# A change to a kernel

A Trainium2 kernel in Tile. Each change is traced through the code before it is run; then its result is given, and at the end why.

## The inputs

The reference program's inputs, by name, type and shape:

~~~text
x: float32 [4, 512, 128, 64]
L0_conv_ln_attn_g: float32 [8192]
L0_conv_ln_attn_b: float32 [8192]
L0_conv_ln_freq_g: float32 [8192]
L0_conv_ln_freq_b: float32 [8192]
L0_conv_ln_time_g: float32 [8192]
L0_conv_ln_time_b: float32 [8192]
L0_conv_Wk: float32 [8192, 64]
L0_conv_Wv: float32 [8192, 64]
L0_conv_Wr: float32 [8192, 64]
L0_conv_Wo: float32 [64, 8192]
L0_conv_w_decay: float32 [64]
L0_conv_freq_W: float32 [64, 64, 3]
L0_conv_freq_b: float32 [64]
L0_conv_time_W: float32 [8192, 1, 3]
L0_conv_time_b: float32 [8192]
L0_conv_time_ln_g: float32 [8192]
L0_conv_time_ln_b: float32 [8192]
L0_conv_ffn_W1: float32 [64, 256]
L0_conv_ffn_b1: float32 [256]
L0_conv_ffn_W2: float32 [256, 64]
L0_conv_ffn_b2: float32 [64]
L1_conv_w_real: float32 [64, 128, 128]
L1_conv_w_imag: float32 [64, 128, 128]
~~~

## The kernel

This version passes the check below.

~~~python
from contextlib import ExitStack
import numpy as np
import concourse.bass as bass
import concourse.tile as tile
from concourse import mybir
from concourse.masks import make_identity
from concourse._compat import with_exitstack
F32 = mybir.dt.float32
AF = mybir.ActivationFunctionType
ALU = mybir.AluOpType
PSUM = bass.MemoryType.PSUM
DRAM = bass.MemoryType.DRAM
P = 128
T = 512
NF = 128
H = 64
D = NF * H
NCH = D // P
SL = 512
NS = D // SL
NPR = NCH // 2
NT = T // P
S = 64
FF = 4 * H
M = 128
KMA = 25
HALO = KMA // 2
MODES = np.concatenate([np.arange(0, M, 2), np.arange(1, M, 2)])
EPS = 1e-5
G1, B1, G2, B2, G3, B3, TB, G4, B4, W0, W1, W2 = range(12)
NAMES = ["one", "a0", "a1", "a2"] + [f"a{k}a{l}" for k in range(3) for l in range(3)]
NAMES += ["ta0", "ta1", "ta2", "f0a0", "f1a0", "f1a1"]
XW = {n: i for i, n in enumerate(NAMES)}
NX = len(NAMES)
NW = NX + 7
NV = 12
NR = 9
def wanted(k):
    r = [0, 32, XW[f"a{k}"], XW[f"ta{k}"]] + [XW[f"a{k}a{l}"] for l in range(3)] + [33 + k]
    r.append((64, 65, None)[k])
    r.append((96, None, None)[k])
    r.append((XW["f0a0"], None, None)[k])
    r.append((XW["f1a0"], XW["f1a1"], None)[k])
    return r
@with_exitstack
def conv_seq_kernel(
    ctx: ExitStack,
    tc: tile.TileContext,
    x: bass.AP,
    xt: bass.AP,
    vecs: bass.AP,
    wkvr: bass.AP,
    wo: bass.AP,
    wdec: bass.AP,
    wconv: bass.AP,
    fbias: bass.AP,
    w1: bass.AP,
    fb1: bass.AP,
    w2: bass.AP,
    fb2: bass.AP,
    wri: bass.AP,
    dft: bass.AP,
    dfte: bass.AP,
    idft: bass.AP,
    avg: bass.AP,
    avgh: bass.AP,
    out: bass.AP,
):
    B = x.shape[0]
    dram = ctx.enter_context(tc.tile_pool(name="dram", bufs=1, space=DRAM))
    x4 = [dram.tile([T, D], F32, tag=f"x4_{b}", name=f"x4_{b}") for b in range(B)]
    layer0(tc, dram, x, xt, vecs, wkvr, wo, wdec, wconv, fbias, w1, fb1, w2, fb2, x4)
    layer1(tc, x4, wri, dft, dfte, idft, avg, avgh, out)
@with_exitstack
def layer0(ctx, tc, dram, x, xt, vecs, wkvr, wo, wdec, wconv, fbias, w1, fb1, w2, fb2, x4):
    nc = tc.nc
    B = x.shape[0]
    x2d = [dram.tile([NCH, P, T], F32, tag=f"x2_{b}", name=f"x2_{b}") for b in range(B)]
    wqd = dram.tile([NCH, P, 4 * S], F32, tag="wqd", name="wqd")
    rowd = dram.tile([NR, NCH, P], F32, tag="rowd", name="rowd")
    const = ctx.enter_context(tc.tile_pool(name="const", bufs=1))
    fr = ctx.enter_context(tc.tile_pool(name="fr", bufs=3))
    bk = ctx.enter_context(tc.tile_pool(name="bk", bufs=2))
    rowp = ctx.enter_context(tc.tile_pool(name="rowp", bufs=1))
    tiny = ctx.enter_context(tc.tile_pool(name="tiny", bufs=2))
    ps_a = ctx.enter_context(tc.tile_pool(name="ps_a", bufs=1, space=PSUM))
    ps_c = ctx.enter_context(tc.tile_pool(name="ps_c", bufs=1, space=PSUM))
    ps_s = ctx.enter_context(tc.tile_pool(name="ps_s", bufs=1, space=PSUM))
    ps_m = ctx.enter_context(tc.tile_pool(name="ps_m", bufs=1, space=PSUM))
    ps_p = ctx.enter_context(tc.tile_pool(name="ps_p", bufs=1, space=PSUM))
    def two(pool, tag):
        return pool.tile([P, 2, SL], F32, tag=tag, name=tag)
    ident = const.tile([P, P], F32, name="ident")
    make_identity(nc, ident)
    mhalf = const.tile([P, NT], F32, name="mhalf")
    nc.gpsimd.memset(mhalf, -0.5)
    mhalf3 = const.tile([P, 3, NT], F32, name="mhalf3")
    nc.gpsimd.memset(mhalf3, -0.5)
    onesd = const.tile([P, 1], F32, name="onesd")
    nc.gpsimd.memset(onesd, 1.0 / D)
    def load(name, src):
        t = const.tile(list(src.shape), F32, name=name)
        nc.scalar.dma_start(t, src)
        return t
    vec = load("vec", vecs)
    wc_sb = load("wc_sb", wconv)
    dec = load("dec", wdec)
    fb_sb = load("fb_sb", fbias)
    wo_sb = load("wo_sb", wo)
    w1_sb = load("w1_sb", w1)
    fb1_sb = load("fb1_sb", fb1)
    w2_sb = load("w2_sb", w2)
    fb2_sb = load("fb2_sb", fb2)
    sel = const.tile([P, 2, 2, S], F32, name="sel")
    for k in range(2):
        for i in range(2):
            nc.vector.tensor_copy(sel[:, k, i, :], ident[:, k * S : (k + 1) * S])
    nc.scalar.activation(dec, dec, AF.Exp)
    nc.scalar.activation(dec, dec, AF.Exp, scale=-1.0)
    decb = const.tile([P, T], F32, name="decb")
    nc.vector.tensor_copy(decb, dec.to_broadcast([P, T]))
    cb = const.tile([P, NCH], F32, name="cb")
    cg = tiny.tile([P, NCH], F32, tag="t0", name="cg", bufs=3)
    pc = two(ps_c, "c")
    for k, v in ((0, B2), (1, G2)):
        o = pc[:, k, :]
        nc.tensor.matmul(o[:, 0:NCH], lhsT=wc_sb[:, 0:P], rhs=vec[:, v, :], start=True, stop=True)
        nc.tensor.matmul(
            o[0:H, 1:NCH], lhsT=wc_sb[H:P, P:], rhs=vec[H:P, v, 0 : NCH - 1], start=False, stop=True,
            skip_group_check=True,
        )
        nc.tensor.matmul(
            o[H:P, 0 : NCH - 1], lhsT=wc_sb[0:H, P:], rhs=vec[0:H, v, 1:NCH], start=False, stop=True,
            skip_group_check=True,
        )
    nc.vector.tensor_scalar(cb, pc[:, 0, 0:NCH], fb_sb, None, ALU.add)
    nc.vector.tensor_scalar_mul(cg, pc[:, 1, 0:NCH], -1.0)
    rows_sb = const.tile([P, NCH // 4, P], F32, name="rows_sb")
    nc.gpsimd.memset(rows_sb, 0.0)
    def to_rows(n, src):
        pg = two(ps_a, "a")
        nc.tensor.transpose(pg[0:NCH, 0, 0:P], src, ident)
        t = tiny.tile([NCH, P], F32, tag="turned", name="turned", bufs=1)
        nc.vector.tensor_copy(t, pg[0:NCH, 0, 0:P])
        nc.scalar.dma_start(rowd[n], t)
    to_rows(8, cg)
    tau = const.tile([P, NCH], F32, name="tau")
    fix = const.tile([P, 2, NCH], F32, name="fix")
    t0 = tiny.tile([P, NCH], F32, tag="t0", name="t0", bufs=3)
    t1 = tiny.tile([P, NCH], F32, tag="t0", name="t1", bufs=3)
    nc.vector.tensor_tensor(t0, vec[:, W0, :], vec[:, B3, :], ALU.mult)
    nc.vector.tensor_tensor(t1, vec[:, W1, :], vec[:, B3, :], ALU.mult)
    nc.vector.tensor_tensor(t1, t1, t0, ALU.add)
    nc.vector.tensor_scalar_mul(fix[:, 0, :], t1, -1.0)
    nc.vector.tensor_scalar_mul(fix[:, 1, :], t0, -1.0)
    nc.vector.tensor_tensor(tau, vec[:, W2, :], vec[:, B3, :], ALU.mult)
    nc.vector.tensor_tensor(tau, tau, t1, ALU.add)
    nc.vector.tensor_tensor(tau, tau, vec[:, TB, :], ALU.add)
    for k in (W0, W1, W2):
        nc.vector.tensor_tensor(vec[:, k, :], vec[:, k, :], vec[:, G3, :], ALU.mult)
    taps = [vec[:, k, :] for k in (W2, W1, W0)]
    sw = const.tile([P, NCH, NW], F32, name="sw")
    def weight(n, a, b=None):
        if b is None:
            nc.vector.tensor_copy(sw[:, :, n], a)
        else:
            nc.vector.tensor_tensor(sw[:, :, n], a, b, ALU.mult)
    nc.gpsimd.memset(sw[:, :, XW["one"] : XW["one"] + 1], 1.0)
    nc.gpsimd.memset(sw[:, :, NX : NX + 1], 1.0)
    for k in range(3):
        weight(XW[f"a{k}"], taps[k])
        weight(XW[f"ta{k}"], taps[k], tau)
        for l in range(3):
            weight(XW[f"a{k}a{l}"], taps[k], taps[l])
        weight(NX + 1 + k, taps[k], taps[k])
    weight(XW["f0a0"], taps[0], fix[:, 0, :])
    weight(XW["f1a0"], taps[0], fix[:, 1, :])
    weight(XW["f1a1"], taps[1], fix[:, 1, :])
    weight(NX + 4, taps[0], taps[1])
    weight(NX + 5, taps[1], taps[2])
    weight(NX + 6, taps[0], taps[2])
    cw = tiny.tile([P, NCH, 8], F32, tag="cw", name="cw", bufs=1)
    nc.vector.tensor_copy(cw[:, :, 0], tau)
    nc.vector.tensor_tensor(cw[:, :, 1], tau, tau, ALU.mult)
    for k in range(2):
        nc.vector.tensor_copy(cw[:, :, 2 + k], fix[:, k, :])
        nc.vector.tensor_tensor(cw[:, :, 4 + k], fix[:, k, :], tau, ALU.mult)
        nc.vector.tensor_tensor(cw[:, :, 6 + k], fix[:, k, :], fix[:, k, :], ALU.mult)
    pc = two(ps_c, "c")
    for c in range(NCH):
        at = dict(start=c == 0, stop=c == NCH - 1)
        nc.tensor.matmul(pc[:, 0, 0:NX], lhsT=onesd.to_broadcast([P, P]), rhs=sw[:, c, 0:NX], **at)
        nc.tensor.matmul(pc[:, 1, 0:8], lhsT=onesd.to_broadcast([P, P]), rhs=cw[:, c, :], **at)
    cx = const.tile([P, NX], F32, name="cx")
    cc = const.tile([P, 8], F32, name="cc")
    nc.vector.tensor_copy(cx, pc[:, 0, 0:NX])
    nc.vector.tensor_copy(cc, pc[:, 1, 0:8])
    taps4 = const.tile([P, 3, NCH], F32, name="taps4")
    for k in range(3):
        nc.vector.tensor_tensor(taps4[:, k, :], taps[k], vec[:, G4, :], ALU.mult)
        to_rows(k, taps4[:, k, :])
    to_rows(3, vec[:, G4, :])
    for n, src in ((4, tau), (6, fix[:, 0, :]), (7, fix[:, 1, :])):
        t0 = tiny.tile([P, NCH], F32, tag="t0", name="t0", bufs=3)
        nc.vector.tensor_tensor(t0, src, vec[:, G4, :], ALU.mult)
        to_rows(n, t0)
    to_rows(5, vec[:, B4, :])
    rowd4 = rowd.rearrange("r (i q) p -> r i q p", q=4)
    for q in range(4):
        nc.scalar.dma_start(rows_sb[32 * q : 32 * q + NR, :, :], rowd4[:, :, q, :])
    first_two = ident[:, 0:2]
    row8 = const.tile([P, 1], F32, name="row8")
    nc.vector.tensor_tensor(row8, ident[:, 8:9], ident[:, 40:41], ALU.add)
    for n in (72, 104):
        nc.vector.tensor_tensor(row8, row8, ident[:, n : n + 1], ALU.add)
    picks = const.tile([P, 3, NV], F32, name="picks")
    nc.gpsimd.memset(picks, 0.0)
    for k in range(3):
        for n, row in enumerate(wanted(k)):
            if row is not None:
                nc.vector.tensor_scalar_mul(picks[:, k, n : n + 1], ident[:, row : row + 1], 1.0 / D)
    s_sb = const.tile([P, SL + 2], F32, name="s_sb")
    nc.gpsimd.memset(s_sb, 0.0)
    prods = [const.tile([P, 2, SL], F32, name=f"prod{k}") for k in range(2)]
    for t in prods:
        nc.gpsimd.memset(t[:, :, 0:2], 0.0)
    sums = {}
    def rsqrt(rs, var, half=mhalf):
        nc.gpsimd.tensor_scalar(rs, var, EPS, None, ALU.add)
        nc.gpsimd.tensor_tensor(rs, rs, half, ALU.pow)
    def small(name, n):
        return tiny.tile([P, n], F32, tag=name, name=name, bufs=1)
    def cols(name):
        return tiny.tile([P, NT], F32, tag=name, name=name)
    def spread(ps, col):
        for t in range(NT):
            nc.tensor.matmul(
                ps[:, t * P : (t + 1) * P], lhsT=col[:, t : t + 1].to_broadcast([P, P]), rhs=ident,
                start=True, stop=True,
            )
    def add_up(st, i, streams, first, last):
        for j in range(2):
            n = 0
            for q, (src, m) in enumerate(zip(streams, (NX, 4, 2, 1))):
                nc.tensor.matmul(
                    st[32 * q : 32 * q + m, :], lhsT=sw[:, 2 * i + j, n : n + m], rhs=src[:, j, :],
                    start=first and j == 0, stop=last and j == 1,
                )
                n += m
    def finish(b, st):
        for q, m in enumerate((NX, 4, 2, 1)):
            nc.scalar.copy(s_sb[32 * q : 32 * q + m, 2:], st[32 * q : 32 * q + m, :])
        pv = two(ps_c, "c")
        for k in range(3):
            for t in range(NT):
                n = (k * NT + t) * NV
                nc.tensor.matmul(
                    pv[:, 0, n : n + NV], lhsT=s_sb[:, t * P + 2 - k : t * P + 2 - k + P],
                    rhs=picks[:, k, :], start=True, stop=True,
                )
        v = small("v", 3 * NT * NV)
        nc.vector.tensor_copy(v, pv[:, 0, 0 : 3 * NT * NV])
        yield CHAIN
        v = v.rearrange("p (k t n) -> p k t n", k=3, t=NT)
        def quad(name):
            return small(name, 3 * NT).rearrange("p (k t) -> p k t", k=3)
        def tt(out, a, b, op=ALU.mult):
            nc.vector.tensor_tensor(out, a, b, op)
        def at_k(c):
            return c.unsqueeze(2).to_broadcast([P, 3, NT])
        def of_all(r):
            return r.unsqueeze(1).to_broadcast([P, 3, NT])
        rs, m, q, u, e = quad("rs3"), quad("m3"), quad("q3"), quad("u3"), quad("e3")
        var = quad("var3")
        tt(var, v[:, :, :, 0], v[:, :, :, 0])
        tt(var, v[:, :, :, 1], var, ALU.subtract)
        rsqrt(rs, var, mhalf3)
        tt(m, v[:, :, :, 0], rs)
        ca = cx[:, XW["a0"] : XW["a0"] + 3]
        tt(q, rs, v[:, :, :, 2])
        tt(u, m, at_k(ca))
        tt(q, q, u, ALU.subtract)
        mean = cols("mean4")
        tt(mean, q[:, 0, :], q[:, 1, :], ALU.add)
        nc.vector.scalar_tensor_tensor(mean, q[:, 2, :], cc[:, 0:1], mean, ALU.add, ALU.add)
        tt(e, rs, v[:, :, :, 7])
        for l in range(3):
            tt(q, of_all(m[:, l, :]), v[:, :, :, 4 + l])
            tt(u, v[:, :, :, 3] if l == 0 else u, q, ALU.subtract)
        nc.vector.scalar_tensor_tensor(e, u, 2.0, e, ALU.mult, ALU.add)
        tt(e, e, rs)
        ct = cx[:, XW["ta0"] : XW["ta0"] + 3]
        nc.vector.tensor_scalar_mul(u, at_k(ct), -2.0)
        for l in range(3):
            cl = cx[:, XW["a0a0"] + l : XW["a0a0"] + 9 : 3]
            tt(q, of_all(m[:, l, :]), at_k(cl))
            tt(u, u, q, ALU.add)
        tt(u, u, m)
        tt(e, e, u, ALU.add)
        tt(q[:, 0:2, :], rs[:, 0:2, :], rs[:, 1:3, :])
        tt(q[:, 0:2, :], q[:, 0:2, :], v[:, 0:2, :, 8])
        tt(q[:, 2, :], rs[:, 0, :], rs[:, 2, :])
        tt(q[:, 2, :], q[:, 2, :], v[:, 0, :, 9])
        nc.vector.scalar_tensor_tensor(e, q, 2.0, e, ALU.mult, ALU.add)
        square = cols("square4")
        tt(square, e[:, 0, :], e[:, 1, :], ALU.add)
        nc.vector.scalar_tensor_tensor(square, e[:, 2, :], cc[:, 1:2], square, ALU.add, ALU.add)
        for k in range(2):
            d = small("d", 1)
            nc.vector.tensor_copy(d, cc[:, 4 + k : 5 + k])
            for l in range(k + 1):
                n = XW[f"f{k}a{l}"]
                f = small("f", 1)
                tt(f, m[:, l, 0:1], cx[:, n : n + 1])
                tt(d, d, f, ALU.subtract)
                tt(f, rs[:, l, 0:1], v[:, l, 0, 10 + k : 11 + k])
                tt(d, d, f, ALU.add)
            nc.vector.scalar_tensor_tensor(d, d, 2.0, cc[:, 6 + k : 7 + k], ALU.mult, ALU.add)
            for dst, what in ((square, d), (mean, cc[:, 2 + k : 3 + k])):
                nc.vector.scalar_tensor_tensor(
                    dst[:, 0:1], what, first_two[:, k : k + 1], dst[:, 0:1], ALU.mult, ALU.add
                )
        rs4, mrs4 = moments(mean, square, 4)
        r = small("r", NT * 8).rearrange("p (t n) -> p t n", n=8)
        for k in range(3):
            nc.vector.scalar_tensor_tensor(r[:, :, k], m[:, k, :], -1.0, rs4, ALU.mult, ALU.mult)
        nc.vector.tensor_scalar_mul(r[:, :, 3], mrs4, -1.0)
        nc.vector.tensor_copy(r[:, :, 4], rs4)
        nc.gpsimd.memset(r[:, :, 5:6], 1.0)
        nc.gpsimd.memset(r[:, :, 6:8], 0.0)
        tt(r[:, 0, 6:8], first_two, rs4[:, 0:1].to_broadcast([P, 2]))
        r4 = small("r4", NT * P).rearrange("p (t q n) -> p t q n", t=NT, q=4)
        nc.gpsimd.memset(r4, 0.0)
        for q4 in range(4):
            nc.vector.tensor_copy(r4[:, :, q4, 0:8], r)
        yield CHAIN
        pr = two(ps_c, "c")
        for t in range(NT):
            nc.tensor.matmul(
                pr[:, 0, t * P : (t + 1) * P], lhsT=r4[:, t, :, :].rearrange("p q n -> p (q n)"),
                rhs=ident, start=True, stop=True,
            )
        rrow = rowp.tile([P, SL], F32, tag="rrow", name="rrow", bufs=2)
        nc.scalar.copy(rrow, pr[:, 0, :])
        carried[b] = *rows(lambda: two(ps_c, "c"), rs[:, 0, :], rs4, "rm3", 2), rrow
    def moments(mean, square, tag):
        var, rs, mrs = cols(f"var{tag}"), cols(f"rs{tag}"), cols(f"mrs{tag}")
        nc.vector.tensor_tensor(var, mean, mean, ALU.mult)
        nc.vector.tensor_tensor(var, square, var, ALU.subtract)
        rsqrt(rs, var)
        nc.vector.tensor_tensor(mrs, mean, rs, ALU.mult)
        return rs, mrs
    def rows(ps, a, b, names, bufs=1):
        pb = ps()
        spread(pb[:, 0, :], a)
        spread(pb[:, 1, :], b)
        both = rowp.tile([P, 2, SL], F32, tag=names, name=names, bufs=bufs)
        nc.scalar.copy(both, pb)
        return both[:, 0, :], both[:, 1, :]
    def pair_of(row):
        return row.unsqueeze(1).to_broadcast([P, 2, SL])
    def front(b):
        def load_x(i):
            xp = two(fr, "xp")
            nc.sync.dma_start(xp, xt[b, 2 * i : 2 * i + 2].rearrange("c p t -> p c t"))
            return xp
        pa = two(ps_a, "a")
        stt = rowp.tile([P, NT, NS, 6], F32, tag="stt", name="stt")
        if b == 0:
            psum_w = two(ps_m, "m")
            psum_q = ps_p.tile([P, SL], F32, tag="p", name="psum_q")
        for i in range(NPR):
            first, last = i == 0, i == NPR - 1
            wq = fr.tile([P, 2, 4 * S + 1], F32, tag="wq", name="wq", bufs=2)
            src = wkvr if b == 0 else wqd
            nc.sync.dma_start(wq[:, :, 0 : 4 * S], src[2 * i : 2 * i + 2].rearrange("c p s -> p c s"))
            xp = load_x(i)
            if b == 0:
                nc.gpsimd.memset(wq[:, :, 4 * S :], 1.0)
                for j in range(2):
                    c = 2 * i + j
                    at = dict(start=c == 0, stop=c == NCH - 1)
                    w = wq[:, j, :]
                    nc.tensor.matmul(psum_w[:, 0, 0:2], lhsT=w[:, 0:P], rhs=vec[:, G1 : B1 + 1, c], **at)
                    nc.tensor.matmul(psum_w[0:S, 1, 0:2], lhsT=w[:, P : P + S], rhs=vec[:, G1 : B1 + 1, c], **at)
                    nc.tensor.matmul(psum_q[S:P, 0 : S + 1], lhsT=w[:, P + S : P + 2 * S], rhs=w[:, P + S :], **at)
                    nc.vector.tensor_scalar_mul(w[:, 0 : 3 * S], w[:, 0 : 3 * S], vec[:, G1, c : c + 1])
                nc.gpsimd.dma_start(wqd[2 * i : 2 * i + 2].rearrange("c p s -> p c s"), wq[:, :, 0 : 4 * S])
            s, h = i // 2, i % 2 * 2
            xk = fr.tile([P, 2, SL], F32, tag="xk", name="xk", bufs=2)
            nc.sync.dma_start(
                xk, x[b, h * P : (h + 2) * P, s * SL : (s + 1) * SL].rearrange("(t p) d -> p t d", p=P)
            )
            for t in range(2):
                nc.vector.bn_stats(stt[:, h + t, s, :], xk[:, t, :])
            for j in range(2):
                for k in range(2):
                    nc.tensor.matmul(
                        pa[:, k, :], lhsT=wq[:, j, k * P : (k + 1) * P], rhs=xp[:, j, :],
                        start=first and j == 0, stop=last and j == 1,
                    )
                yield 1.72
        kvrg = fr.tile([P, 2, SL], F32, tag="z", name="kvrg")
        nc.scalar.copy(kvrg, pa)
        mv = tiny.tile([P, NT, 2], F32, tag="mv", name="mv")
        for t in range(NT):
            nc.vector.bn_aggr(mv[:, t, :], stt[:, t, :, :])
        rs, sq = cols("rs1"), cols("sq1")
        mean = cols("mean1")
        nc.vector.tensor_copy(mean, mv[:, :, 0])
        nc.vector.tensor_tensor(sq, mean, mean, ALU.mult)
        nc.vector.tensor_tensor(sq, sq, mv[:, :, 1], ALU.add)
        var = cols("var1")
        nc.vector.tensor_copy(var, mv[:, :, 1])
        rsqrt(rs, var)
        if b == 0:
            w_sb = const.tile([P, 2, 2], F32, name="w_sb")
            nc.vector.tensor_copy(w_sb[:, 0, :], psum_w[:, 0, 0:2])
            nc.vector.tensor_copy(w_sb[0:S, 1, :], psum_w[0:S, 1, 0:2])
            pw = two(ps_c, "c")
            for q, (k, n) in enumerate(((0, P), (1, P), (0, S))):
                nc.tensor.matmul(
                    pw[:, 0, 2 * q : 2 * q + 2], lhsT=sel[0:n, k, :, :].rearrange("p i s -> p (i s)"),
                    rhs=w_sb[0:n, q // 2, :], start=True, stop=True,
                )
            gw = sums["gw"] = const.tile([P, 3], F32, name="gw")
            bw = sums["bw"] = const.tile([P, 3], F32, name="bw")
            pw3 = pw[:, 0, 0:6].rearrange("p (q k) -> p q k", k=2)
            nc.vector.tensor_scalar_mul(gw, pw3[:, :, 0], -1.0)
            nc.vector.tensor_copy(bw, pw3[:, :, 1])
            qo = sums["qo"] = const.tile([P, S + 1], F32, name="qo")
            nc.vector.tensor_copy(qo[S:P, 0:S], psum_q[S:P, 0:S])
            nc.vector.tensor_scalar_mul(qo[S:P, S:], psum_q[S:P, S : S + 1], 1.0 / D)
        gw, bw, qo = sums["gw"], sums["bw"], sums["qo"]
        rb, mb = rows(lambda: two(ps_c, "c"), rs, mean, "rm")
        yield CHAIN
        pk = two(ps_a, "a")
        for k in range(2):
            nc.tensor.matmul(
                pk[:, k, :], lhsT=sel[:, k, :, :].rearrange("p i s -> p (i s)"), rhs=kvrg[:, 0, :],
                start=True, stop=True,
            )
        kv = fr.tile([P, 2, SL], F32, tag="x1", name="kv")
        for k in range(2):
            nc.vector.scalar_tensor_tensor(kv[:, k, :], mb, gw[:, k : k + 1], pk[:, k, :], ALU.mult, ALU.add)
            nc.vector.tensor_tensor(kv[:, k, :], kv[:, k, :], rb, ALU.mult)
        pr = two(ps_a, "a")
        nc.tensor.matmul(
            pr[:, 0, :], lhsT=sel[0:S, 0, :, :].rearrange("p i s -> p (i s)"), rhs=kvrg[0:S, 1, :],
            start=True, stop=True,
        )
        nc.vector.tensor_scalar(kv[:, 1, :], kv[:, 1, :], bw[:, 1:2], None, ALU.add)
        nc.vector.scalar_tensor_tensor(kv[:, 0, :], kv[:, 0, :], bw[:, 0:1], kv[:, 1, :], ALU.add, ALU.mult)
        yield CHAIN
        state = rowp.tile([P, SL], F32, tag="state", name="state")
        nc.vector.tensor_tensor_scan(state, decb, kv[:, 0, :], 0.0, ALU.mult, ALU.add)
        rg = rowp.tile([P, SL], F32, tag="rg", name="rg")
        nc.vector.scalar_tensor_tensor(rg, mb, gw[:, 2:3], pr[:, 0, :], ALU.mult, ALU.add)
        nc.vector.tensor_tensor(rg, rg, rb, ALU.mult)
        nc.scalar.activation(rg, rg, AF.Sigmoid, bias=bw[:, 2:3])
        rst = rowp.tile([P, SL], F32, tag="rst", name="rst")
        nc.vector.tensor_tensor(rst, rg, state, ALU.mult)
        yield CHAIN
        pq = two(ps_c, "c")
        nc.tensor.matmul(pq[S:P, 0, :], lhsT=qo[S:P, 0:S], rhs=rst[S:P, :], start=True, stop=True)
        hs = rowp.tile([P, SL], F32, tag="rg", name="hs")
        nc.vector.scalar_tensor_tensor(hs[S:P, :], kvrg[S:P, 1, :], 2.0, pq[S:P, 0, :], ALU.mult, ALU.add)
        nc.vector.tensor_tensor(hs[S:P, :], hs[S:P, :], rst[S:P, :], ALU.mult)
        pe = two(ps_a, "a")
        for t in range(NT):
            tt = slice(t * P, (t + 1) * P)
            nc.tensor.matmul(pe[:, 0, t : t + 1], lhsT=rst[S:P, tt], rhs=qo[S:P, S:], start=True, stop=True)
            nc.tensor.matmul(pe[:, 1, t : t + 1], lhsT=hs[S:P, tt], rhs=onesd[S:P, :], start=True, stop=True)
        mean2 = cols("mean2")
        nc.vector.tensor_tensor(mean2, pe[:, 0, 0:NT], mean, ALU.add)
        nc.vector.tensor_tensor(sq, pe[:, 1, 0:NT], sq, ALU.add)
        rs, mrs = moments(mean2, sq, 2)
        rb, mb = rows(lambda: two(ps_c, "c"), rs, mrs, "rm")
        mrow = rowp.tile([P, SL], F32, tag="mrow", name="mrow")
        nc.vector.tensor_scalar(mrow, mb, row8, None, ALU.mult)
        yield CHAIN
        st = ps_s.tile([P, SL], F32, tag="s", name="st")
        x1s, zs = {}, {}
        def attend(i):
            xp = load_x(i)
            at = two(ps_a, "a")
            for j in range(2):
                js = slice(j * S, (j + 1) * S)
                nc.tensor.matmul(at[:, j, :], lhsT=wo_sb[js, i, :], rhs=rst[js, :], start=True, stop=True)
            x1 = x1s[i] = two(fr, "x1")
            nc.vector.tensor_tensor(x1, at, xp, ALU.add)
            z = zs[i] = two(fr, "z")
            for j in range(2):
                c = 2 * i + j
                nc.vector.scalar_tensor_tensor(z[:, j, :], x1[:, j, :], vec[:, G2, c : c + 1], rb, ALU.mult, ALU.mult)
        def convolve(i):
            z = zs[i]
            cv = two(ps_c, "c")
            for j in range(2):
                c = 2 * i + j
                q = c % 4 * 32
                nc.tensor.matmul(
                    cv[:, j, :], lhsT=rows_sb[q : q + NR, c // 4, :], rhs=mrow[q : q + NR, :],
                    start=True, stop=False,
                )
            for j in range(2):
                if 2 * i + j > 0:
                    prev = z[:, 0, :] if j else zs[i - 1][:, 1, :]
                    nc.tensor.matmul(cv[0:H, j, :], lhsT=wc_sb[H:P, P:], rhs=prev[H:P, :], start=False,
                                     stop=False)
                if 2 * i + j < NCH - 1:
                    after = zs[i + 1][:, 0, :] if j else z[:, 1, :]
                    nc.tensor.matmul(cv[H:P, j, :], lhsT=wc_sb[0:H, P:], rhs=after[0:H, :], start=False,
                                     stop=False)
            for j in range(2):
                nc.tensor.matmul(cv[:, j, :], lhsT=wc_sb[:, 0:P], rhs=z[:, j, :], start=False, stop=True)
            for j in range(2):
                c = 2 * i + j
                nc.scalar.activation(cv[:, j, :], cv[:, j, :], AF.Gelu_apprx_tanh, bias=cb[:, c : c + 1])
            x2 = two(bk, "x2")
            nc.vector.tensor_tensor(x2, cv, x1s.pop(i), ALU.add)
            nc.gpsimd.dma_start(x2d[b][2 * i : 2 * i + 2].rearrange("c p t -> p c t"), x2)
            sq2 = two(bk, "sq")
            nc.scalar.activation(sq2, x2, AF.Square)
            for k in range(2):
                nc.gpsimd.tensor_tensor(prods[k][:, :, k + 1 :], x2[:, :, k + 1 :], x2[:, :, : SL - k - 1], ALU.mult)
            zs.pop(i - 1, None)
            return x2, sq2, *prods
        waiting = None
        for i in range(NPR + 2):
            if i < NPR:
                attend(i)
                yield 0.86
            if waiting is not None:
                n, streams = waiting
                add_up(st, n, streams, n == 0, n == NPR - 1)
                waiting = None
                yield 1.72
            if 0 < i <= NPR:
                waiting = (i - 1, convolve(i - 1))
                yield 4.3
        yield from finish(b, st)
    carried = {}
    AHEAD = 0.06
    CHAIN = 4.0
    def back(b):
        r3, r4, rrow = carried.pop(b)
        def residual(i):
            x2 = two(bk, "kx")
            nc.sync.dma_start(x2, x2d[b][2 * i : 2 * i + 2].rearrange("c p t -> p c t"))
            xr = bk.tile([P, 2, SL + 2], F32, tag="kr", name="xr")
            nc.gpsimd.memset(xr[:, :, 0:2], 0.0)
            nc.vector.tensor_tensor(xr[:, :, 2:], x2, pair_of(r3), ALU.mult)
            pr = two(ps_c, "c")
            for j in range(2):
                c = 2 * i + j
                q = c % 4 * 32
                nc.tensor.matmul(
                    pr[:, j, :], lhsT=rows_sb[q : q + 8, c // 4, :], rhs=rrow[q : q + 8, :], start=True, stop=True
                )
            x3 = two(bk, "k3")
            for j in range(2):
                c = slice(2 * i + j, 2 * i + j + 1)
                nc.scalar.activation(x3[:, j, :], xr[:, j, 2:], AF.Copy, scale=taps4[:, 0, c])
                for k in (1, 2):
                    nc.vector.scalar_tensor_tensor(
                        x3[:, j, :], xr[:, j, 2 - k : SL + 2 - k], taps4[:, k, c], x3[:, j, :], ALU.mult, ALU.add
                    )
            nc.vector.tensor_tensor(x3, x3, pair_of(r4), ALU.mult)
            nc.vector.tensor_tensor(x3, pr, x3, ALU.add)
            nc.vector.tensor_tensor(x3, x3, x2, ALU.add)
            return x3
        x3s = {0: residual(0)}
        mids, x4s, obs = {}, {}, {}
        def widen(c, m):
            x3 = x3s[c // 2][:, c % 2, :]
            pm = two(ps_m, "m")
            for h in range(2):
                hs = slice(h * H, (h + 1) * H)
                nc.tensor.matmul(
                    pm[:, h, :], lhsT=w1_sb[hs, m * P : (m + 1) * P], rhs=x3[hs, :], start=True, stop=True
                )
            mid = mids[c, m] = bk.tile([P, 2, SL], F32, tag="mid", name="mid", bufs=3)
            nc.scalar.activation(mid, pm, AF.Gelu_apprx_tanh, bias=fb1_sb[:, m : m + 1])
        def narrow(c):
            pa = ps_p.tile([P, SL], F32, tag="p", name="pa")
            for m in range(2):
                mid = mids.pop((c, m))
                for h in range(2):
                    nc.tensor.matmul(
                        pa[h * H : (h + 1) * H, :], lhsT=w2_sb[:, m, :], rhs=mid[:, h, :],
                        start=(m == 0), stop=(m == 1),
                    )
            x4t = x4s[c] = bk.tile([P, SL], F32, tag="x4t", name="x4t")
            nc.vector.scalar_tensor_tensor(x4t, pa, fb2_sb, x3s[c // 2][:, c % 2, :], ALU.add, ALU.add)
            if c % 2:
                x3s.pop(c // 2)
        def store(c):
            x4t = x4s.pop(c)
            pt = ps_p.tile([P, NT, P], F32, tag="p", name="pt")
            for t in range(NT):
                nc.tensor.transpose(pt[:, t, :], x4t[:, t * P : (t + 1) * P], ident)
            s = c // 4
            if c % 4 == 0:
                obs[s] = bk.tile([P, NT, SL], F32, tag="ob", name="ob")
            nc.scalar.copy(obs[s][:, :, c % 4 * P : (c % 4 + 1) * P], pt)
            if c % 4 == 3:
                nc.gpsimd.dma_start(
                    x4[b][:, s * SL : (s + 1) * SL].rearrange("(t p) d -> p t d", p=P), obs.pop(s)
                )
        yield CHAIN
        for c in range(NCH + 1):
            if c < NCH:
                widen(c, 0)
            if c % 2 == 0 and c // 2 + 1 < NPR:
                x3s[c // 2 + 1] = residual(c // 2 + 1)
            if c > 0:
                narrow(c - 1)
            yield 1.0
            if c < NCH:
                widen(c, 1)
            if c > 0:
                store(c - 1)
            yield 1.0
    whole_front = 3.44 * NPR + 6.0 * CHAIN + 6.88 * NPR
    whole_back = CHAIN + 2.0 * (NCH + 1)
    with tc.manual_schedule(engines={nc.tensor.engine}):
        fronts = (weight / whole_front for b in range(B) for weight in front(b))
        done = 0.0
        for b in range(B):
            while b not in carried:
                done += next(fronts)
            at = b + 1.0 + AHEAD
            for weight in back(b):
                at += weight / whole_back
                while done < at:
                    share = next(fronts, None)
                    if share is None:
                        break
                    done += share
@with_exitstack
def layer1(ctx, tc, x4, wri, dft, dfte, idft, avg, avgh, out):
    nc = tc.nc
    B = len(x4)
    CG = 4
    const = ctx.enter_context(tc.tile_pool(name="const1", bufs=1))
    spec = ctx.enter_context(tc.tile_pool(name="spec", bufs=1))
    io = ctx.enter_context(tc.tile_pool(name="io", bufs=2))
    ps = ctx.enter_context(tc.tile_pool(name="ps", bufs=4, space=PSUM))
    def load(name, src):
        t = const.tile(list(src.shape), F32, name=name)
        nc.scalar.dma_start(t, src)
        return t
    dft_sb = load("dft_sb", dft)
    dfte_sb = load("dfte_sb", dfte)
    idft_sb = load("idft_sb", idft)
    avg_sb = load("avg_sb", avg)
    avgh_sb = load("avgh_sb", avgh)
    def bank(tag):
        return ps.tile([P, SL], F32, tag=tag, name=tag)
    def evacuate(i, dst, src):
        if i % 2:
            nc.scalar.copy(dst, src)
        else:
            nc.vector.tensor_copy(dst, src)
    def slab(b, s):
        xin = io.tile([P, NT, SL], F32, tag="xin", name="xin", bufs=3)
        nc.sync.dma_start(
            xin, x4[b][:, s * SL : (s + 1) * SL].rearrange("(c p) d -> p c d", p=P)
        )
        return xin
    def transform(b, xf):
        for s in range(NS):
            c = slice(s * SL, (s + 1) * SL)
            xin = slab(b, s)
            edge = io.tile([H, SL], F32, tag="edge", name="edge")
            for r in range(2):
                nc.scalar.dma_start(edge[32 * r : 32 * r + HALO, :], x4[b][0:HALO, c])
                nc.scalar.dma_start(edge[32 * r + HALO : 32 * r + 2 * HALO, :], x4[b][T - HALO : T, c])
            uv = []
            for op in (ALU.add, ALU.subtract):
                t = io.tile([P, 2, SL], F32, tag=f"uv{len(uv)}", name="uv")
                nc.vector.tensor_tensor(t, xin[:, 0:2, :], xin[:, 2:4, :], op)
                uv.append(t)
            pf = [bank("a"), bank("a")]
            for r in range(2):
                at = slice(32 * r, 32 * r + 2 * HALO)
                for h in range(2):
                    hs = slice(h * H, (h + 1) * H)
                    nc.tensor.matmul(pf[r][hs, :], lhsT=dfte_sb[at, hs], rhs=edge[at, :], start=True, stop=False)
            for r in range(2):
                for i in range(2):
                    for h in range(2):
                        nc.tensor.matmul(
                            pf[r][h * H : (h + 1) * H, :], lhsT=dft_sb[:, h, i, r, :], rhs=uv[h][:, i, :],
                            start=False, stop=(i == 1),
                        )
            for r in range(2):
                nc.scalar.copy(xf[:, r, c], pf[r])
    def mix(b, xf):
        xc = xf.rearrange("p r (n c) -> p r n c", c=H)
        for g in range(H // CG):
            w = io.tile([P, CG, 3, M], F32, tag="w", name="w", bufs=3)
            nc.sync.dma_start(w[:, :, 0:2, :], wri[:, g * CG : (g + 1) * CG, :, :])
            nc.gpsimd.tensor_scalar(w[:, :, 2, :], w[:, :, 1, :], -1.0, 0.0, ALU.mult, ALU.add)
            py = [bank("b"), bank("b")]
            for r in range(2):
                for j in range(CG):
                    c = g * CG + j
                    o = py[r][:, j * NF : (j + 1) * NF]
                    nc.tensor.matmul(o, lhsT=w[:, j, r, :], rhs=xc[:, 0, :, c], start=True, stop=False)
                    nc.tensor.matmul(
                        o, lhsT=w[:, j, 2 if r == 0 else 0, :], rhs=xc[:, 1, :, c],
                        start=False, stop=True,
                    )
            for r in range(2):
                evacuate(
                    r,
                    xc[:, r, :, g * CG : (g + 1) * CG],
                    py[r].rearrange("p (c n) -> p n c", c=CG),
                )
    def invert(b, xf):
        halves = {}
        def waves(s):
            c = slice(s * SL, (s + 1) * SL)
            out = []
            for i in range(2):
                eo = [bank("a"), bank("a")]
                for r in range(2):
                    for h in range(2):
                        hs = slice(h * H, (h + 1) * H)
                        nc.tensor.matmul(
                            eo[h], lhsT=idft_sb[hs, r, i, :], rhs=xf[hs, r, c],
                            start=(r == 0), stop=(r == 1),
                        )
                even = io.tile([P, SL], F32, tag="even", name="even")
                nc.scalar.copy(even, eo[0])
                pm = []
                for k, op in enumerate((ALU.add, ALU.subtract)):
                    t = io.tile([P, SL], F32, tag=f"pm{i}{k}", name="pm")
                    nc.vector.tensor_tensor(t, even, eo[1], op)
                    pm.append(t)
                out.append(pm)
            halves[s] = out
        def trends(s):
            c = slice(s * SL, (s + 1) * SL)
            xin = slab(b, s)
            halo = io.tile([P, SL], F32, tag="halo", name="halo")
            for j in range(NT):
                at = 32 * j
                if j > 0:
                    nc.sync.dma_start(halo[at : at + HALO, :], x4[b][j * P - HALO : j * P, c])
                    at += HALO
                if j + 1 < NT:
                    nc.sync.dma_start(halo[at : at + HALO, :], x4[b][(j + 1) * P : (j + 1) * P + HALO, c])
            po = [bank("b") for _ in range(NT)]
            for j in range(NT):
                nc.tensor.matmul(po[j], lhsT=avg_sb[:, j, :], rhs=xin[:, j, :], start=True, stop=False)
            for j in range(NT):
                at = slice(32 * j, 32 * j + (HALO if j in (0, NT - 1) else 2 * HALO))
                nc.tensor.matmul(po[j], lhsT=avgh_sb[at, :], rhs=halo[at, :], start=False, stop=True)
            ob = io.tile([P, NT, SL], F32, tag="ob1", name="ob1")
            pm = halves.pop(s)
            for j in range(NT):
                nc.vector.tensor_tensor(ob[:, j, :], po[j], pm[j % 2][j // 2], ALU.add)
            nc.scalar.dma_start(out[b, :, c].rearrange("(c p) d -> p c d", p=P), ob)
        for s in range(NS + 1):
            if s < NS:
                waves(s)
            if s > 0:
                trends(s - 1)
    with tc.manual_schedule(engines={nc.tensor.engine}):
        for b in range(B):
            xf = spec.tile([P, 2, D], F32, tag="xf", name="xf")
            transform(b, xf)
            mix(b, xf)
            invert(b, xf)
def _constants():
    a = np.zeros((T, T))
    for t in range(T):
        for s in range(t - HALO, t + KMA - HALO):
            a[t, min(max(s, 0), T - 1)] += 1.0 / KMA
    around = np.zeros((T, T))
    for t in range(T):
        for s in range(t - HALO, t + KMA - HALO):
            around[t, s % T] += 1.0 / KMA
    k, n = MODES, np.arange(T)
    angle = 2.0 * np.pi * ((k[:, None] * n[None, :]) % T) / T
    waves = np.stack([np.cos(angle), -np.sin(angle)])
    dft = waves @ (np.eye(T) - around)
    dft = np.stack([dft[:, :H, : T // 2], dft[:, H:, : T // 2]])
    at = np.concatenate([np.arange(HALO), np.arange(T - HALO, T)])
    edge = (waves @ (around - a))[:, :, at]
    dfte = np.zeros((2, 32, M))
    dfte[:, : 2 * HALO] = edge.transpose(0, 2, 1)
    weight = np.where(k == 0, 1.0, 2.0)[:, None] / T
    idft = waves * weight
    idft[1, k == 0] = 0.0
    tiles = [slice(i * P, (i + 1) * P) for i in range(NT)]
    avg = np.stack([a[s, s].T for s in tiles], axis=1)
    avgh = np.zeros((NT, 32, P))
    for j, s in enumerate(tiles):
        at = [t for t in range(s.start - HALO, s.start) if t >= 0]
        at += [t for t in range(s.stop, s.stop + HALO) if t < T]
        avgh[j, : len(at)] = a[s][:, at].T
    c = {
        "dft": dft.transpose(3, 0, 1, 2).reshape(2, P, 2, 2, H).transpose(1, 2, 0, 3, 4),
        "dfte": dfte.reshape(2 * 32, M),
        "idft": idft[:, :, : T // 2].reshape(2, M, 2, P).transpose(1, 0, 2, 3),
        "avg": avg,
        "avgh": avgh.reshape(P, P),
    }
    return {n: v.astype(np.float32) for n, v in c.items()}
def _inputs(x, i):
    def cols(v):
        return v.reshape(NCH, P).T
    time_w = i["time_W"].reshape(D, 3)
    vecs = [i[n] for n in ("ln_attn_g", "ln_attn_b", "ln_freq_g", "ln_freq_b", "ln_time_g")]
    vecs += [i[n] for n in ("ln_time_b", "time_b", "time_ln_g", "time_ln_b")]
    vecs += [time_w[:, k] for k in range(3)]
    wkvr = np.concatenate([i["Wk"], i["Wv"], i["Wr"], i["Wo"].T], axis=1)
    wo = i["Wo"].reshape(S, NPR, 2, P).transpose(2, 0, 1, 3)
    taps = i["freq_W"].transpose(2, 1, 0)
    wconv = np.zeros((P, 3 * H), np.float32)
    for a in range(2):
        for b in range(2):
            wconv[a * H : (a + 1) * H, b * H : (b + 1) * H] = taps[a - b + 1]
    wconv[H:, 2 * H :] = taps[0]
    wconv[:H, 2 * H :] = taps[2]
    b = x.shape[0]
    a = {
        "x": x.reshape(b, T, D),
        "xt": x.reshape(b, T, D).transpose(0, 2, 1).reshape(b, NCH, P, T),
        "vecs": np.stack([cols(v) for v in vecs], axis=1),
        "wkvr": wkvr.reshape(NCH, P, 4 * S),
        "wo": wo.reshape(P, NPR, P),
        "wdec": np.concatenate([i["w_decay"]] * 2)[:, None],
        "wconv": wconv,
        "fbias": np.concatenate([i["freq_b"]] * 2)[:, None],
        "w1": np.concatenate([i["ffn_W1"]] * 2, axis=0),
        "fb1": i["ffn_b1"].reshape(2, P).T,
        "w2": i["ffn_W2"].reshape(2, P, H).transpose(1, 0, 2),
        "fb2": np.concatenate([i["ffn_b2"]] * 2)[:, None],
        "wri": np.stack([i["w_real"], i["w_imag"]], axis=2)[:, MODES][..., MODES].transpose(1, 0, 2, 3),
        **_constants(),
    }
    return {n: np.ascontiguousarray(v) for n, v in a.items()}
def kernel(**inputs):
    import concourse.bacc as _bacc
    from concourse.bass_utils import run_bass_kernel_spmd as _run
    given = {n.split("_conv_", 1)[-1]: np.asarray(v) for n, v in inputs.items()}
    x = given.pop("x")
    arrays = _inputs(x, given)
    nc = _bacc.Bacc("TRN2", target_bir_lowering=False, num_devices=1)
    args = [nc.dram_tensor(f"in_{n}", v.shape, F32, kind="ExternalInput").ap() for n, v in arrays.items()]
    args.append(nc.dram_tensor("out_0", (x.shape[0], T, D), F32, kind="ExternalOutput").ap())
    with tile.TileContext(nc) as tc:
        conv_seq_kernel(tc, *args)
    r = _run(nc, [{f"in_{n}": v for n, v in arrays.items()}], core_ids=[0])
    return r.results[0]["out_0"].reshape(x.shape)
~~~

## The check

Each version is built for the chip and then run in the instruction-level simulator with its race detector on. The run must end, and the outputs must be finite and agree with the reference within bounds. A version can fail by a data race, a semaphore race, a deadlock, NaN or inf, wrong values, a read of memory that it has not written, or a refusal by the build. The simulator fills memory that was never written with NaN and refuses most reads of bytes that still belong to an earlier tile. Tile gives a tile its slot at its first write; tiles of one tag take their slots in the order in which the code first writes them, while other ready work may be reordered; a deadlock over slots is found when the kernel is built.

## Change 1, to the kernel above

~~~diff
--- before.py
+++ after.py
@@ -221,9 +221,10 @@
                 nc.vector.tensor_scalar_mul(picks[:, k, n : n + 1], ident[:, row : row + 1], 1.0 / D)
     s_sb = const.tile([P, SL + 2], F32, name="s_sb")
     nc.gpsimd.memset(s_sb, 0.0)
-    prods = [const.tile([P, 2, SL], F32, name=f"prod{k}") for k in range(2)]
-    for t in prods:
-        nc.gpsimd.memset(t[:, :, 0:2], 0.0)
+    prods = [[const.tile([P, 2, SL], F32, name=f"prod{k}{i}") for k in range(2)] for i in range(2)]
+    for k in range(2):
+        for i in range(2):
+            nc.gpsimd.memset(prods[i][k][:, :, 0:2], 0.0)
     sums = {}
     def rsqrt(rs, var, half=mhalf):
         nc.gpsimd.tensor_scalar(rs, var, EPS, None, ALU.add)
@@ -329,7 +330,7 @@
         nc.gpsimd.memset(r[:, :, 5:6], 1.0)
         nc.gpsimd.memset(r[:, :, 6:8], 0.0)
         tt(r[:, 0, 6:8], first_two, rs4[:, 0:1].to_broadcast([P, 2]))
-        r4 = small("r4", NT * P).rearrange("p (t q n) -> p t q n", t=NT, q=4)
+        r4 = bk.tile([P, SL], F32, tag="x4t", name="r4").rearrange("p (t q n) -> p t q n", t=NT, q=4)
         nc.gpsimd.memset(r4, 0.0)
         for q4 in range(4):
             nc.vector.tensor_copy(r4[:, :, q4, 0:8], r)
@@ -493,6 +494,7 @@
             for j in range(2):
                 c = 2 * i + j
                 nc.vector.scalar_tensor_tensor(z[:, j, :], x1[:, j, :], vec[:, G2, c : c + 1], rb, ALU.mult, ALU.mult)
+        streams = {}
         def convolve(i):
             z = zs[i]
             cv = two(ps_c, "c")
@@ -512,6 +514,7 @@
                     after = zs[i + 1][:, 0, :] if j else z[:, 1, :]
                     nc.tensor.matmul(cv[H:P, j, :], lhsT=wc_sb[0:H, P:], rhs=after[0:H, :], start=False,
                                      stop=False)
+            yield 2.58
             for j in range(2):
                 nc.tensor.matmul(cv[:, j, :], lhsT=wc_sb[:, 0:P], rhs=z[:, j, :], start=False, stop=True)
             for j in range(2):
@@ -522,23 +525,21 @@
             nc.gpsimd.dma_start(x2d[b][2 * i : 2 * i + 2].rearrange("c p t -> p c t"), x2)
             sq2 = two(bk, "sq")
             nc.scalar.activation(sq2, x2, AF.Square)
-            for k in range(2):
-                nc.gpsimd.tensor_tensor(prods[k][:, :, k + 1 :], x2[:, :, k + 1 :], x2[:, :, : SL - k - 1], ALU.mult)
+            pr = prods[i % 2]
+            for k, eng in enumerate((nc.vector, nc.gpsimd)):
+                eng.tensor_tensor(pr[k][:, :, k + 1 :], x2[:, :, k + 1 :], x2[:, :, : SL - k - 1], ALU.mult)
             zs.pop(i - 1, None)
-            return x2, sq2, *prods
-        waiting = None
-        for i in range(NPR + 2):
+            streams[i] = (x2, sq2, *pr)
+            yield 1.72
+        for i in range(NPR + 3):
+            if 1 < i < NPR + 2:
+                yield from convolve(i - 2)
             if i < NPR:
                 attend(i)
                 yield 0.86
-            if waiting is not None:
-                n, streams = waiting
-                add_up(st, n, streams, n == 0, n == NPR - 1)
-                waiting = None
+            if i > 2:
+                add_up(st, i - 3, streams.pop(i - 3), i == 3, i == NPR + 2)
                 yield 1.72
-            if 0 < i <= NPR:
-                waiting = (i - 1, convolve(i - 1))
-                yield 4.3
         yield from finish(b, st)
     carried = {}
     AHEAD = 0.06
@@ -558,6 +559,7 @@
                 nc.tensor.matmul(
                     pr[:, j, :], lhsT=rows_sb[q : q + 8, c // 4, :], rhs=rrow[q : q + 8, :], start=True, stop=True
                 )
+            nc.vector.tensor_tensor(x2, pr, x2, ALU.add)
             x3 = two(bk, "k3")
             for j in range(2):
                 c = slice(2 * i + j, 2 * i + j + 1)
@@ -567,7 +569,6 @@
                         x3[:, j, :], xr[:, j, 2 - k : SL + 2 - k], taps4[:, k, c], x3[:, j, :], ALU.mult, ALU.add
                     )
             nc.vector.tensor_tensor(x3, x3, pair_of(r4), ALU.mult)
-            nc.vector.tensor_tensor(x3, pr, x3, ALU.add)
             nc.vector.tensor_tensor(x3, x3, x2, ALU.add)
             return x3
         x3s = {0: residual(0)}
@@ -580,7 +581,7 @@
                 nc.tensor.matmul(
                     pm[:, h, :], lhsT=w1_sb[hs, m * P : (m + 1) * P], rhs=x3[hs, :], start=True, stop=True
                 )
-            mid = mids[c, m] = bk.tile([P, 2, SL], F32, tag="mid", name="mid", bufs=3)
+            mid = mids[c, m] = bk.tile([P, 2, SL], F32, tag="mid", name="mid")
             nc.scalar.activation(mid, pm, AF.Gelu_apprx_tanh, bias=fb1_sb[:, m : m + 1])
         def narrow(c):
             pa = ps_p.tile([P, SL], F32, tag="p", name="pa")
@@ -610,12 +611,12 @@
                 )
         yield CHAIN
         for c in range(NCH + 1):
+            if c > 0:
+                narrow(c - 1)
             if c < NCH:
                 widen(c, 0)
             if c % 2 == 0 and c // 2 + 1 < NPR:
                 x3s[c // 2 + 1] = residual(c // 2 + 1)
-            if c > 0:
-                narrow(c - 1)
             yield 1.0
             if c < NCH:
                 widen(c, 1)
~~~

### Trace

1. Hunks, in order.
 - `prods` becomes four const tiles (`prod00` to `prod11`, 4 KiB each per partition) with four memsets.
 - `r4` moves from `tiny` to `bk`, tag `x4t` (2 slots).
 - `streams = {}` is new in `front`.
 - `convolve` becomes a generator with `yield 2.58` between its edge matmuls and its centre matmuls into `cv` (`ps_c`, tag `c`), and a final `yield 1.72`.
 - The lag-1 product moves to the vector engine; the pair `prods[i % 2]` is used.
 - The loop runs to NPR+3, with convolve at lag 2 and add_up at lag 3.
 - `residual` adds `pr` into `x2` early.
 - `mid` drops to 2 slots.
 - `narrow(c - 1)` moves before `widen(c, 0)`.

2. Four prods. Columns 0:2 of each are zeroed by `nc.gpsimd.memset(prods[i][k][:, :, 0:2], 0.0)`, and the products write from k+1 on. For k=1 columns 0 and 1 stay zero; for k=0 column 0 does. All bytes read by `add_up` are therefore written. The operands are F32 in SBUF, legal on the vector engine and GpSimd. Pair i%2 is rewritten at convolve(i+2), after add_up(i) in code, and Tile's dependencies cover that reuse.

3. Space: const grows by 8 KiB, tiny falls by 2 KiB, mid falls by 4 KiB, net +2 KiB. The total is close, so it is added in bytes per partition.
 - const is 61408, of which wo_sb is 16384, prods 16384, rows_sb 8192, sw 6656 and vec 3072.
 - fr: 12288 + 4160 + 8192 + 12288 + 12288 = 49216.
 - bk: five tags of 8192, plus 8256 (`kr`), 4096 (`x4t`) and 16384 (`ob`) = 69696.
 - rowp: 4096 + 8192 + 4096 + 1536 + 4 × 2048 = 26112.
 - tiny: about 5376.
 The sum is 211808 against about 208 KiB = 212992, which the Trainium skill's SBUF page gives as usable. It fits by roughly 1.2 KB.

4. Front loop by hand, NPR = 32.
 - i=0 and i=1: only attend. i=2: convolve(0) reads zs[0] and zs[1], then attend(2).
 - i=3: convolve(1) reads zs[0], zs[1], zs[2] and pops zs[0]; attend(3) takes the `z` slot of z(0), whose readers precede it; add_up(0) has first true (`i == 3`).
 - i=33: convolve(31) needs no zs[32], since 2i+j < 63 fails for j=1. i=34: add_up(31) with last true.
 - `x2` and `sq`: at most streams i-3 and i-2 are live, two slots.
 The lag is consistent.

5. Back: does `mid` with two slots hold? narrow(c-1) pops both mids, and its matmuls precede widen(c,0) on the PE, so both slots free in order. `x2` in `residual` is read into `xr` before being overwritten by pr + x2, so the final sum keeps the same terms. Both changes are sound.

6. `r4` in `x4t`: between its writes and its matmuls lies one `yield CHAIN`, 4/354.24 = 0.0113 of front, against 1/134 = 0.0075 per back step. At most two back steps come between, holding one narrow. If x4t(c-1) is live, store(c-1) frees it before narrow(c) needs the slot. The two slots suffice.

7. `yield 2.58` inside convolve. Question: what else takes tag `c` while `cv` is half built? `ps_c` has `bufs=1`, and one tile is two banks. Back's `residual` runs `pr = two(ps_c, "c")` and writes it with PE matmuls. If the interleaver enters `residual` at that yield, pr is first written after cv in code and needs cv's only slot. That slot frees after the gelu and `nc.vector.tensor_tensor(x2, cv, ...)`, which need the matmuls `lhsT=wc_sb[:, 0:P], rhs=z[:, j, :]`, and those come after the yield. PE order is fixed by `tc.manual_schedule(engines={nc.tensor.engine})`. The question is whether the schedule actually lands there.

8. The driver. whole_front = 110.08 + 24 + 220.16 = 354.24; whole_back = 4 + 130 = 134. front(1)'s weights count from done = 1. `at` starts at 1.06, gains 4/134 for CHAIN, then 1/134 per step. residual(m+1) is in the step with c = 2m, entered after 4m unit yields. At that point front has paused at the first cumulative weight at or above U = 354.24 × (0.06 + (4 + 4m)/134) = 31.829 + 10.574m.

9. Front's cumulative weights: first loop 110.08; four CHAINs 126.08; attend(0) 126.94; attend(1) 127.80. i=2: 130.38 (mid convolve), 132.10, 132.96. i=3: 135.54 (mid), 137.26, 138.12, 139.84. From i=4 to i=31 each trip adds 6.88, with its mid-convolve pause 2.58 after the trip's start.

10. m=9: U = 127.00, pause at 127.80, no cv open. m=10: U = 137.57, pause at 138.12, after attend(3), cv(1) finished. m=11: U = 148.15; trip i=5 starts at 146.72, so the first pause at or above U is 149.30, the `yield 2.58` inside convolve(3). Back then runs c = 22: narrow(21), widen(22,0), residual(12), and 12 < 32 holds.

11. PE order there: the row and neighbour matmuls of cv(3), narrow(21), widen(22,0), the two pr matmuls of residual(12), and only later the centre matmuls of cv(3). The pr matmul waits for cv(3)'s slot; that waits for readers of the completed cv; those wait for centre matmuls queued behind pr. The Trainium skill's TensorE page says MATMULs start and complete in program order, so the PE cannot step round it. The cycle is closed.

12. Could there be no second batch? With B = 1, `while b not in carried: done += next(fronts)` would exhaust the generator as carried[0] is set and raise StopIteration, also in the passing code. B is therefore at least 2, and front(1) does run under back(0).

13. Could the early `nc.vector.tensor_tensor(x2, pr, x2, ALU.add)` help? It releases pr sooner, but pr never obtains the slot. Before the change, every `c` tile had its last matmul and its reader issued before the next yield, so no such hold existed.

14. Weighing: prods, r4, mid and the lag indices all close, and space fits narrowly. The slot cycle on `ps_c` between cv(3) and residual(12)'s pr is fixed by the code's own order on the PE and is met on every schedule. The forecast is a deadlock, most likely found over slots when the kernel is built.

Verdict before the run: it deadlocks (chance of passing: 3 in 100).

### Result

The version deadlocked.

~~~text
DeadlockException: Deadlock detected!
Tile d_6205 (needed by I-6206, InstTensorCopy from kernel.py::311) is waiting for a slot of tag 'd' (without tag= or offset=, a tile's tag is its name) of pool 'tiny' (bufs=1); all of that tag's slots are held by d_6195.
Tile wq_6335 (needed by I-6336, InstDMACopy from kernel.py::377) is waiting for a slot of tag 'wq' (without tag= or offset=, a tile's tag is its name) of pool 'fr' (bufs=2); all of that tag's slots are held by wq_6275, wq_6311.
Tile kx_4095 (needed by I-4096, InstDMACopy from kernel.py::551) is waiting for a slot of tag 'kx' (without tag= or offset=, a tile's tag is its name) of pool 'bk' (bufs=2); all of that tag's slots are held by kx_3857, kx_3978.
Tile xp_4124 (needed by I-4125, InstDMACopy from kernel.py::366) is waiting for a slot of tag 'xp' (without tag= or offset=, a tile's tag is its name) of pool 'fr' (bufs=3); all of that tag's slots are held by xp_3897, xp_3956, xp_4046.
Tile c_3862 (needed by I-3863, InstMatmult from kernel.py::559) is waiting for a slot of tag 'c' (without tag= or offset=, a tile's tag is its name) of pool 'ps_c' (bufs=1); all of that tag's slots are held by c_3838.
Tile k3_3987 (needed by I-3988, InstActivation from kernel.py::566) is waiting for a slot of tag 'k3' (without tag= or offset=, a tile's tag is its name) of pool 'bk' (bufs=2); all of that tag's slots are held by k3_3749, k3_3866.
Tile xr_4226 (needed by I-4227, InstMemset from kernel.py::553) is waiting for a slot of tag 'kr' of pool 'bk' (bufs=2); all of that tag's slots are held by xr_3980, xr_4097.
If the tiles on a line above must be live at the same time, raise bufs= for their tag or give some of them another tag.
  line 858, in kernel: with tile.TileContext(nc) as tc:
~~~

## Trying a fix

Steps 7 and 11 found this. `c_3862`, needed by the matmul of line 559 in `residual`, waits for the only slot of `ps_c`, held by `c_3838`, likely the half-built `cv`. The repair tried here pauses only once `cv` has its centre matmuls and readers in the code, so the inner `yield 2.58` goes.

~~~diff
--- before.py
+++ after.py
@@ -515,5 +515,4 @@
                     nc.tensor.matmul(cv[H:P, j, :], lhsT=wc_sb[0:H, P:], rhs=after[0:H, :], start=False,
                                      stop=False)
-            yield 2.58
             for j in range(2):
                 nc.tensor.matmul(cv[:, j, :], lhsT=wc_sb[:, 0:P], rhs=z[:, j, :], start=False, stop=True)
@@ -531,5 +530,5 @@
             zs.pop(i - 1, None)
             streams[i] = (x2, sq2, *pr)
-            yield 1.72
+            yield 4.3
         for i in range(NPR + 3):
             if 1 < i < NPR + 2:
~~~

Every tile of tag `c` now gets its last matmul and its readers before a pause, so `pr` never queues on the PE ahead of what frees its slot. The final `yield 4.3` keeps the loop's weight at 220.16. The convolve and add_up lags, two `mid` slots and `r4` in `x4t` still close on recount. The remaining risk is a hold over `x4t` that the first deadlock hid; it looks small. Chance of passing: 90 in 100.

The patched version passed the check.

The run confirms that the paused `cv` was the fault and that, without the inner pause, the lags, the two `mid` slots, `r4` in `x4t` and the space hold together; no hunk was tested alone, and the patched version was not run on a chip. The patch cures the fault. It gives up the split of `convolve`: `back` can no longer issue PE work between its edge and centre matmuls. No other place needs mending.

## Why change 1 failed

The rule is that a generator must not yield while it holds the only slot of a tag, if the other generator first writes a tile of that tag on the PE during that pause and the work that frees the slot needs PE instructions queued after the yield. It comes from `bufs=1` on `ps_c` together with `tc.manual_schedule(engines={nc.tensor.engine})`. Before the change, each `cv` got its last matmul and its readers before any yield.

On a chip. The build stops while the instructions are being ordered, so no program exists and nothing reaches a chip.

The trace in hindsight. The forecast was right. Steps 7 to 11 decided it, and they hold: slot, driver, then PE order. Recounted, 354.24 × (0.06 + 48/134) gives 148.15, and the first pause at or above it is 149.30. The message prints no trip number, so convolve(3) and residual(12) rest on the weights alone. Step 3 recounts to 211808 bytes. The failing result shows a front running under a back, as step 12 inferred. The patched version keeps `r4` in `x4t` and two `mid` slots and passes, which agrees with steps 5 and 6, though no run tested either hunk alone.

To carry over. When a yield is inserted before the PE work that lets a tile's slot go, and PE order is manual, check every tile of that tag that the other generator can request at that pause against the slots still free, running the interleaver's weights to see whether it lands there.
